# A change to a kernel

A Trainium2 kernel in raw Bass. Each change is traced through the code before it is run; then its result is given, and at the end why.

## The inputs

From the reference program:

~~~python
kernel_name = 'mk_conv_preact_d2_conv_nchw128_r2_3a5c0e'
~~~

The reference program's inputs, by name, type and shape:

~~~text
x: float32 [8, 64, 80, 80]
L0_conv_w_off: float32 [18, 64, 3, 3]
L0_conv_b_off: float32 [18]
L0_conv_w_conv: float32 [64, 64, 3, 3]
L0_conv_b_conv: float32 [64]
L1_conv_gamma: float32 [64]
L1_conv_beta: float32 [64]
L1_conv_w1: float32 [128, 64]
L1_conv_b1: float32 [128]
L1_conv_w2: float32 [64, 128]
L1_conv_b2: float32 [64]
~~~

## The kernel

This version passes the check below. Parts that the changes do not touch are left out, as marked.

~~~python
import itertools
from contextlib import ExitStack
import numpy as np
import concourse.bass as bass
from concourse import mybir
F32 = mybir.dt.float32
BF16 = mybir.dt.bfloat16
F16 = mybir.dt.float16
I32 = mybir.dt.int32
ALU = mybir.AluOpType
ACT = mybir.ActivationFunctionType
AX = mybir.AxisListType
N_IMG, C, H, W = 8, 64, 80, 80
PAIRS = N_IMG // 2
PX = H * W
P = 2 * C
TAPS = 9
GEN = 9
HID = 2 * C
HP, WP = H + 2, W + 2
BAND = 8
BANDS = H // BAND
BPX = BAND * W
TILES = BPX // 128
NT = BANDS * TILES
ROWS = 4
CPX = ROWS * W
CHUNKS = H // ROWS
# ... lines 29 to 34 stand in the diff
LN_SHIFT = 2.0 ** 30
# ... lines 36 to 43 stand in the diff
def constants():
    c = np.zeros((P, N_CONST), np.float32)
    def put(name, a):
        c[:a.shape[0], _COLS[name][0]:_COLS[name][1]] = a
# ... lines 48 to 50 left out
    row = np.arange(2 * OFFC)
    sel = np.zeros((P, 4))
# ... lines 53 to 57 left out
    blk = np.zeros((P, 32))
# ... lines 59 to 61 left out
    for name, part in (("hash_hi", code // 256 * 256), ("hash_lo", code % 256)):
        m = np.zeros((P, 32))
        m[k, k // C] = np.tile(part, 2)
        put(name, m)
# ... lines 66 to 79 stand in the diff
        self.eng, self.sem, self.base, self.n = eng, sem, 0, 0
    def link(self, ins):
        ins.then_inc(self.sem, 1)
        self.n += 1
        self.eng.wait_ge(self.sem, self.base + self.n)
# ... lines 85 to 87 left out
        self.per = per
    def end(self, iterations):
# ... lines 90 to 96 stand in the diff
        def sem(name):
            return ctx.enter_context(nc.semaphore(name))
        cst = sb("cst", [P, N_CONST])
        def const(name, rows=P):
            a, b = _COLS[name]
            return cst[0:rows, a:b]
# ... lines 103 to 110 left out
        vec = sb("vec", [P, 8])
        b_conv, gamma, beta, b1, b2 = (vec[:, k:k + 1] for k in range(5))
# ... lines 113 to 119 stand in the diff
        zbuf = sb("zbuf", [P, HP * WP])
        gat = sb("gat", [P, 2, TILES, 2, 2 * ENTRY])
# ... lines 122 to 127 left out
        hsum = sb("hsum", [P, 2, BAND * (W // 2)])
# ... lines 129 to 132 left out
        enh = sb("enh", [P, PX])
        at = 0
# ... lines 135 to 144 left out
        stats = sb("stats", [P, CHUNKS * 6])
        stats_a = sb("stats_a", [P, 16 * 6])
        sv = sb("sv", [P, 24])
        sa = sb("sa", [P, 24])
        pos = sb("pos", [P, NT * 2, 2])
        cell = sb("cell", [P, NT * 2, 2])
        tent = sb("tent", [P, 2, NT * 2, 2])
# ... lines 152 to 178 stand in the diff
        setup_dve = sem("setup_dve"); setup_pe = sem("setup_pe"); ready = sem("ready"); pool_zero = sem("pool_zero"); table_zero = sem("table_zero")
        x_in = [sem(f"x_in{k}") for k in range(2)]
        dve = sem("dve"); act_own = sem("act_own")
        grp_in = sem("grp_in"); grp_out = sem("grp_out"); ln_in = sem("ln_in"); ln_out = sem("ln_out")
        norm_a = sem("norm_a"); norm_b = sem("norm_b")
        g_ok = sem("g_ok"); z_ps = sem("z_ps"); z_sb = sem("z_sb"); t_ps = sem("t_ps"); tok_ok = sem("tok_ok")
        tok_out = [sem(f"tok_out{k}") for k in range(2)]
        z_shift = sem("z_shift"); off_ps = sem("off_ps"); idx_ok = sem("idx_ok")
        staged = [sem(f"staged{k}") for k in range(2)]
        gat_in = [sem(f"gat_in{k}") for k in range(2)]
        corners_ok = sem("corners_ok"); high_ok = sem("high_ok"); wtok_ok = sem("wtok_ok"); biased = sem("biased"); w_ps = sem("w_ps"); w_sb = sem("w_sb"); w_end = sem("w_end")
# ... lines 190 to 200 stand in the diff
        def sweep(eng, step, own=None, links=0):
            step(0, 0, 0, 0)
# ... lines 203 to 210 left out
        def rows(buf, first, n=BAND, width=W, col=0, wide=W):
            return buf[:, bass.ds(first * wide, n * wide)].rearrange("p (r w) -> p r w", w=wide)[:, :, col:col + width]
# ... lines 213 to 220 stand in the diff
                sp.dma_start(conv_raw[half * C:(half + 1) * C, :],
                             w_conv_d.rearrange("o c a b -> o (c a b)")).then_inc(w_in, 16)
                sp.dma_start(w1_raw[:, half, :], w1_d).then_inc(w_in, 16)
# ... lines 224 to 231 left out
            for q in range(PAIRS):
                for im in range(2):
                    a = im * IMG_ENTRIES
                    sp.dma_start(tables[q][a:a + W, 0:C], zbuf[0:W, 0:C]).then_inc(table_zero, 16)
                    sp.dma_start(tables[q][a + PX:a + PX + W, C:2 * C], zbuf[0:W, 0:C]).then_inc(table_zero, 16)
            for q in ROUNDS:
                cur, last, nxt = 0 <= q < PAIRS, q >= 1, q + 1 < PAIRS
                if last:
                    with sp.Fori(0, BANDS // 2) as i:
                        for u in range(2):
                            at = (i * 2 + u) * BPX
# ... lines 243 to 249 stand in the diff
                with sp.Fori(0, BANDS // 2) as i:
                    for u in range(2):
                        if nxt:
                            sp.wait_ge(tok_ok, AHEAD + BANDS * (q + 1) + i * 2 + u + 1)
# ... lines 254 to 263 left out
                if nxt:
                    sp.wait_ge(z_sb, AHEAD + CHUNKS * (q + 2))
                    for t in range(TAPS):
                        dy, dx = t // 3, t % 3
                        src = zbuf[t:2 * OFFC:TAPS, :].rearrange("p (h w) -> p h w", w=WP)[:, dy:dy + H, dx:dx + W]
                        sp.dma_start(zbuf[64 + t:64 + 2 * OFFC:TAPS, 0:PX].rearrange("p (h w) -> p h w", w=W), src)\
                          .then_inc(z_shift, 16)
                if cur:
                    for u in range(2):
                        sp.wait_ge(m_out[u], AHEAD + 16 * 3 * (BANDS // 2) * (q + 1))
# ... lines 274 to 279 stand in the diff
            for counter in (biased, z_ps, t_ps, wtok_ok, z_sb, tok_ok, w_sb, w_ps, x1_ok, m_ps, m_sb, feat_ok, h_sb, f_ps, y_ok, r_done, conv_ps, *tok_out, *m_out):
                pool.sem_inc(counter, AHEAD)
# ... lines 282 to 291 stand in the diff
                    pool.wait_ge(tok_out[k], AHEAD + 16 * 4 * (BANDS // 2) * (q + 1))
                before = (BANDS // 2) * q
# ... lines 294 to 307 left out
        def _(act):
# ... lines 309 to 316 left out
            for q in ROUNDS:
                cur, last, nxt = 0 <= q < PAIRS, q >= 1, q + 1 < PAIRS
                x = xb[q % 2]
                def relu(b, k):
# ... lines 321 to 324 left out
                    for im in range(2):
                        ins = nc.scalar.activation(hid[:, im, :], ps[:, 4 + im, 0:CPX], ACT.Relu, bias=b1)
                    ins.then_inc(h_sb, 1)
                def step(b, n, u, behind):
                    if last:
                        relu(b, 0)
                    if cur:
                        act.wait_ge(corners_ok, BANDS * q + b + 1)
                        act.wait_ge(w_ps, AHEAD + BANDS * q + b - 1)
                        act.wait_ge(c_in, 16)
# ... lines 335 to 341 stand in the diff
                    if cur:
# ... lines 343 to 350 left out
                        for im in range(2):
                            ins = nc.scalar.activation(wring[:, u, im, 1:1 + BAND, 1:1 + W], image[:, im], ACT.Copy)
# ... lines 353 to 376 left out
                with act.Fori(0, BANDS // 2) as i:
                    for u in range(2):
                        at = (i * 2 + u) * BPX
                        band = BANDS * q + i * 2 + u
                        band_a = BANDS * (q + 1) + i * 2 + u
                        if nxt:
# ... lines 383 to 392 stand in the diff
                            nc.scalar.activation(d_band[:, u, :], d_band[:, u, :], ACT.Abs)
                            nc.scalar.activation(s_band[:, u, :], src, ACT.Sign, bias=sv[:, 8:9], scale=sv[:, 7:8])
                            nc.scalar.activation(q_band[:, u, :], src, ACT.Square, bias=sv[:, 8:9], scale=sv[:, 7:8]).then_inc(feat_ok, 1)
# ... lines 396 to 402 left out
                        if cur:
                            nc.scalar.activation(enh[:, bass.ds(at, BPX)], src, ACT.Identity,
                                                 bias=sv[:, 16:17], scale=sv[:, 15:16]).then_inc(enh_ok, 1)
                            act.wait_ge(m_out[u], AHEAD + 16 * 3 * ((BANDS // 2) * q + i))
                            for k in range(2):
                                act.wait_ge(m_ps, AHEAD + 2 * band + k + 1)
                                act.wait_ge(c_in, 16)
                                nc.scalar.activation(m_band[:, u, k * CPX:(k + 1) * CPX], ps[0:96, 2 + k, 0:CPX],
                                                     ACT.Copy).then_inc(m_sb, 1)
# ... lines 412 to 427 stand in the diff
                    nc.scalar.activation(rn[:, 2], rn[:, 1], ACT.Exp, scale=-0.5).then_inc(r_act, 1)
                    act.wait_ge(r_dve, (before + i) * 5 + 4)
                    nc.scalar.activation(sel[:, 0], sim[:, :, :], ACT.Exp).then_inc(r_act, 1)
        @block.vector
        def _(v):
            own = Chain(v, dve)
            def link(ins):
                own.link(ins)
# ... lines 436 to 449 left out
            for o in range(2):
                link(nc.vector.tensor_scalar(sv[:, 22 + o:23 + o], sv[:, 20 + o:21 + o], 1.0 / TAPS, None, ALU.mult))
                link(nc.vector.tensor_scalar(grid_b[:, :, o], const("grid").rearrange("p (t o) -> p t o", o=2)[:, :, o],
                                             sv[:, 22 + o:23 + o], None, ALU.add))
# ... lines 454 to 459 stand in the diff
            link(nc.vector.scalar_tensor_tensor(out=conv_scale[:, 0:1], in0=conv_scale[:, 1:2], scalar=-1.0, in1=conv_scale[:, 0:1],
# ... lines 461 to 464 left out
            for a in range(2):
                ins = nc.vector.tensor_scalar(dup[:, :, a, :], conv_raw[0:C, :].rearrange("p (c t) -> p t c", t=TAPS),
# ... lines 467 to 495 left out
            for q in ROUNDS:
                cur, last, nxt = 0 <= q < PAIRS, q >= 1, q + 1 < PAIRS
                x, other = xb[q % 2], xb[(q + 1) % 2]
# ... lines 499 to 505 stand in the diff
                def output(b, k):
                    chunk = b * 2 + k
                    v.wait_ge(f_ps, AHEAD + CHUNKS * (q - 1) + chunk + 1)
# ... lines 509 to 520 stand in the diff
                                                 hs[:, :, 0, :], hs[:, :, 1, :], ALU.add))
# ... lines 522 to 551 left out
                if cur:
# ... lines 553 to 558 left out
                    nc.vector.tensor_copy(sv[:, 18:20], sv[:, 0:2]).then_inc(grp_in, 1)
                    link(nc.vector.tensor_copy(xd[:, 1:41, 0:42:41], xd[:, 1:41, 1:41:39]))
                    link(nc.vector.tensor_copy(xd[:, 0:42:41, :], xd[:, 1:41:39, :]))
                if nxt:
# ... lines 563 to 569 stand in the diff
                    link(nc.vector.bn_aggr(sa[:, 0:2], stats_a[:, :]))
# ... lines 571 to 591 left out
                    nc.vector.tensor_scalar(blk_r[:, :], const("blk"), sv[:, 7:8], None, ALU.mult).then_inc(norm_b, 1)
                    v.wait_ge(wtok_ok, AHEAD + BANDS * (q + 1))
                with v.Fori(0, BANDS // 2) as i:
                    if cur:
                        own.loop(i, 8)
                    for u in range(2):
                        band = BANDS * q + i * 2 + u
                        if cur:
# ... lines 600 to 607 left out
                            for a in range(2):
# ... lines 609 to 615 stand in the diff
                            v.wait_ge(tok_out[u], AHEAD + 16 * 4 * ((BANDS // 2) * (q + 1) + i))
                            nc.vector.tensor_copy(tok[:, u].rearrange("p t i c -> p (t i c)"),
                                                  flat[:, 6 * u * 512:6 * u * 512 + BPX]).then_inc(tok_ok, 1)
# ... lines 619 to 655 left out
                nc.vector.tensor_scalar(diag[:, 0:4], const("ident", 4)[:, 0:4], diag[:, 4:5], None, ALU.mult).then_inc(sm_dve, 1)
# ... lines 657 to 667 left out
                link(nc.vector.tensor_scalar(kmap[:], kmap[:], MAGIC, MAGIC, ALU.add, ALU.subtract))
# ... lines 669 to 707 stand in the diff
                    def rlink(ins):
                        k_own[0] += 1
                        ins.then_inc(r_own, 1)
# ... lines 711 to 730 stand in the diff
                    for _ in range(2):
                        rlink(nc.vector.tensor_tensor(rn[:, 3], rn[:, 2], rn[:, 2], ALU.mult))
                        rlink(nc.vector.tensor_tensor(rn[:, 3], rn[:, 3], rn[:, 0], ALU.mult))
                        rlink(nc.vector.tensor_scalar(rn[:, 3], rn[:, 3], -0.5, 1.5, ALU.mult, ALU.add))
# ... lines 735 to 776 stand in the diff
                pe.wait_ge(grp_in, n + 1)
                nc.tensor.matmul(ps[:, bank, 0:2], const("group"), t[:, 18:20], start=True, stop=True).then_inc(grp_out, 1)
            pe.wait_ge(c_in, 16)
            ident = const("ident")
            pe.wait_ge(ready, 1)
            for t in range(TAPS):
                ins = nc.tensor.transpose(ps[:, t // 8, (t % 8) * C:(t % 8 + 1) * C], conv_dup[:, t * P:(t + 1) * P],
# ... lines 784 to 787 left out
            nc.tensor.transpose(ps[:, 2, 0:C], w2_raw[:, :], const("ident", C)[:, 0:C]).then_inc(setup_pe, 1)
            pe.wait_ge(ready, 2)
            for q in ROUNDS:
# ... lines 791 to 877 left out
                if nxt:
                    pe.wait_ge(tok_ok, AHEAD + BANDS * (q + 2))
                    pe.wait_ge(z_shift, 16 * TAPS * (q + 2))
                    for n in range(NT):
                        ins = nc.tensor.matmul(ps[:, 6, 4 * n:4 * n + 4], zbuf[64:64 + 2 * OFFC, n * P:(n + 1) * P],
                                               cst[64:64 + 2 * OFFC, _COLS["selz"][0]:_COLS["selz"][1]], start=True, stop=True)
                    ins.then_inc(off_ps, 1)
                if not cur:
                    continue
                pe.wait_ge(sm_dve, 5 * q + 1)
                nc.tensor.transpose(ps[0:4, 7, 0:H], mm[:, 0:4], const("ident", H)[:, 0:H]).then_inc(sm_pe, 1)
# ... lines 889 to 923 stand in the diff
        "L1_conv_w1", "L1_conv_b1", "L1_conv_w2", "L1_conv_b2"]
def kernel(**inputs):
# ... lines 926 to 928 left out
    arrays, args = {}, []
    for name in _INS:
# ... lines 931 to 934 left out
        args.append(nc.dram_tensor(name, a.shape, F32, kind="ExternalInput").ap())
    arrays["consts"] = constants()
# ... lines 937 to 942 stand in the diff
    return r.results[0]["y"].reshape(N_IMG, C, H, W)
~~~

## The check

Each version is built for the chip and then run in the instruction-level simulator with its race detector on. The run must end, and the outputs must be finite and agree with the reference within bounds. A version can fail by a data race, a semaphore race, a deadlock, NaN or inf, wrong values, a read of memory that it has not written, or a refusal by the build. The simulator fills memory that was never written with NaN and refuses most reads of bytes that still belong to an earlier tile.

## Change 1, to the kernel above

~~~diff
--- before.py
+++ after.py
@@ -29,6 +29,11 @@
 EPS = 1e-5
 ENTRY = 2 * C
 IMG_ENTRIES = W + PX
+X0 = W + 1
+SEG = 16
+SPR = W // SEG
+SLOTS = P // SEG
+NSEG = H * SPR + SLOTS
 AHEAD = 64
 MAGIC = 12582912.0
 OFFC = 2 * TAPS
@@ -36,8 +41,8 @@
 _COLS = {}
 _n = 0
 for _name, _w in [("ident", P), ("group", P), ("selz", 4), ("grid", NT * 2), ("blk", 32), ("hash_hi", 32),
-                  ("hash_lo", 32), ("tri", H), ("pair", H), ("iota", H), ("hval", 1), ("one", 1),
-                  ("lower", GEN * GEN), ("rowmask", HP)]:
+                  ("hash_lo", 32), ("tri", H), ("pair", H), ("iota", NSEG), ("place", 1 + SPR), ("one", 1),
+                  ("lower", GEN * GEN), ("frame", HP)]:
     _COLS[_name] = (_n, _n + _w)
     _n += _w
 N_CONST = _n
@@ -66,14 +71,14 @@
     h = np.arange(H)
     put("tri", (h[:, None] < h[None, :]) * 1.0)
     put("pair", (h[:, None] == h[None, :]) * 1.0 + (h[:, None] + 1 == h[None, :]))
-    put("iota", np.tile(h, (P, 1)))
-    put("hval", h[:, None])
+    put("iota", np.tile(np.arange(NSEG), (P, 1)))
+    put("place", np.concatenate([h[:, None], np.tile(np.arange(SPR), (H, 1))], 1))
     put("one", np.ones((P, 1)))
     j = np.arange(GEN)
     put("lower", np.tile((j[None, :] < j[:, None]).reshape(1, -1) * 1.0, (P, 1)))
     m = np.ones((P, HP))
     m[:, [0, -1]] = 0.0
-    put("rowmask", m)
+    put("frame", m)
     return c
 class Chain:
     def __init__(self, eng, sem):
@@ -90,7 +95,7 @@
         assert self.n == self.per, (self.n, self.per)
         self.base, self.n = self.saved
         self.n += iterations * self.per
-def program(nc, x_d, w_off_d, b_off_d, w_conv_d, b_conv_d, gamma_d, beta_d, w1_d, b1_d, w2_d, b2_d, const_d, tables, sums, out_d):
+def program(nc, x_d, w_off_d, b_off_d, w_conv_d, b_conv_d, gamma_d, beta_d, w1_d, b1_d, w2_d, b2_d, const_d, tables, sums, kmap_d, out_d):
     with ExitStack() as ctx:
         def sb(name, shape, dt=F32):
             return ctx.enter_context(nc.sbuf_tensor(name, shape, dt))
@@ -113,7 +118,7 @@
         grid_b = sb("grid_b", [P, NT, 2])
         hash_lhs = sb("hash_lhs", [P, 2, 32], BF16)
         blk_bf = sb("blk_bf", [P, 32], BF16)
-        xb = [sb(f"xb{k}", [P, HP * W]) for k in range(2)]
+        xb = [sb(f"xb{k}", [P, X0 + PX + 2 * W]) for k in range(2)]
         g_band = sb("g_band", [P, 2, BPX])
         d_band = sb("d_band", [P, 2, BPX])
         m_band = sb("m_band", [96, 2, BPX])
@@ -152,27 +157,35 @@
         ent = sb("ent", [P, NT * 2])
         maps = sb("maps", [H, 4, 2, W])
         fl = sb("fl", [H, 2, 2, W])
-        kmap = sb("kmap", [H, 2, W])
-        kcol = sb("kcol", [H, 2, H])
+        kmap_px = sb("kmap_px", [H, W, 2])
+        kmap = kmap_px[:].rearrange("p w i -> p i w")
+        counts_b = sb("counts_b", [P, 2])
+        seg = sb("seg", [H, 5, SPR])
+        segi = sb("segi", [H, 2, 2, SPR])
+        place = sb("place", [H, 1 + SPR], BF16)
         mm = sb("mm", [H, 12])
         diag = sb("diag", [4, 8])
         ones4 = sb("ones4", [4, H])
-        hot = sb("hot", [H, H + 1])
-        lst = sb("lst", [1, H + 2], I32)
+        hot = sb("hot", [H, SPR, NSEG], BF16)
+        lst = sb("lst", [1, 2, NSEG], I32)
+        runs = sb("runs", [1, 2], I32)
         cum = sb("cum", [1, 2])
         blk_r = sb("blk_r", [P, 32])
-        grow = sb("grow", [P, 3, WP])
-        gsq = d_band[:].rearrange("p u n -> p (u n)")[:, GEN * W:GEN * W + 3 * WP].rearrange("p (a w) -> p a w", a=3)
-        prod = d_band[:].rearrange("p u n -> p (u n)")[:, 0:GEN * W].rearrange("p (j w) -> p j w", w=W)
-        rn = sb("rn", [H, 6, GEN, 2])
-        sim = sb("sim", [H, 2, GEN])
-        cmp = sb("cmp", [H, 2, 2, GEN, GEN])
-        sel = sb("sel", [H, 6, 2, GEN])
-        dent = sb("dent", [H, 2, 2])
-        wrep = m_band[0:H].rearrange("p u n -> p (u n)")[:, 0:GEN * P].rearrange("p (j i c) -> p j i c", j=GEN, i=2)
-        agg = hsum[:, 1, 0:2 * W].rearrange("p (a w) -> p a w", a=2)
+        patch = sb("patch", [P, SLOTS, 3, SEG + 2])
+        prod = d_band[:].rearrange("p u n -> p (u n)")[:, 0:GEN * P].rearrange("p (j w) -> p j w", w=P)
+        rn = sb("rn", [P, 6, GEN, 2])
+        sim = sb("sim", [P, 2, GEN])
+        cmp = sb("cmp", [P, 2, 2, GEN, GEN])
+        sel = sb("sel", [P, 6, 2, GEN])
+        dent = sb("dent", [P, 2, 2])
+        wrep = sb("wrep", [P, GEN, 2, C])
+        gsq = wrep[:].rearrange("p j i c -> p j (i c)")
+        agg = sb("agg", [P, 2, P])
         def windows(dy):
-            return bass.AP(grow[:].tensor, grow[:, dy, 0:1].offset, [list(grow[:].ap[0]), [1, 3], [1, W]])
+            return bass.AP(patch[:].tensor, patch[:, 0, dy, 0:1].offset,
+                           [list(patch[:].ap[0]), [1, 3], [3 * (SEG + 2), SLOTS], [1, SEG]])
+        def split_pixels(t):
+            return t.rearrange("p j (s w) -> p j s w", s=SLOTS)
         ps = ctx.enter_context(nc.psum_tensor("ps", [P, 8, 512], F32))
         flat = ps[:, :, :].rearrange("p b n -> p (b n)")
         c_in = sem("c_in"); w_in = sem("w_in")
@@ -190,11 +203,11 @@
         conv_ps = sem("conv_ps"); x1_ok = sem("x1_ok")
         d_ok = sem("d_ok"); feat_ok = sem("feat_ok"); m_ps = sem("m_ps"); m_sb = sem("m_sb"); enh_ok = sem("enh_ok")
         maps_in = sem("maps_in")
-        sm_pe = sem("sm_pe"); sm_dve = sem("sm_dve"); lst_ok = sem("lst_ok")
+        sm_pe = sem("sm_pe"); sm_dve = sem("sm_dve"); lst_ok = sem("lst_ok"); kmap_ok = sem("kmap_ok"); kmap_out = sem("kmap_out"); counts_in = sem("counts_in")
         r_act = sem("r_act"); r_dve = sem("r_dve"); r_pe = sem("r_pe"); r_own = sem("r_own"); r_done = sem("r_done")
         ln_r = sem("ln_r")
         h_ps = sem("h_ps"); h_sb = sem("h_sb"); f_ps = sem("f_ps"); y_ok = sem("y_ok")
-        y_out = sem("y_out"); r_done2 = sem("r_done2")
+        y_out = sem("y_out"); r_done2 = sem("r_done2"); r_rows = sem("r_rows"); r_placed = sem("r_placed")
         m_out = [sem(f"m_out{k}") for k in range(2)]
         block = ctx.enter_context(nc.Block())
         ROUNDS = range(-1, PAIRS + 1)
@@ -213,8 +226,8 @@
         @block.sync
         def _(sp):
             sp.dma_start(cst[:, :], const_d).then_inc(c_in, 16)
-            sp.dma_start(xb[0][:, W:W + PX], x_d[0]).then_inc(x_in[0], 16)
-            sp.dma_start(xb[1][:, W:W + PX], x_d[1]).then_inc(x_in[1], 16)
+            sp.dma_start(xb[0][:, X0:X0 + PX], x_d[0]).then_inc(x_in[0], 16)
+            sp.dma_start(xb[1][:, X0:X0 + PX], x_d[1]).then_inc(x_in[1], 16)
             for half in range(2):
                 sp.dma_start(w_off_raw[half * C:(half + 1) * C, :].rearrange("c (o t) -> c o t", t=TAPS),
                              w_off_d.rearrange("o c a b -> c o (a b)")).then_inc(w_in, 16)
@@ -243,7 +256,7 @@
                             sp.wait_ge(y_ok, AHEAD + CHUNKS * (q - 1) + (i * 2 + u) * 2 + 2)
                             sp.dma_start(out_d[q - 1][:, bass.ds(at, BPX)], enh[:, bass.ds(at, BPX)]).then_inc(y_out, 16)
                             if nxt:
-                                sp.dma_start(xb[(q + 1) % 2][:, bass.ds(at + W, BPX)], x_d[q + 1][:, bass.ds(at, BPX)])\
+                                sp.dma_start(xb[(q + 1) % 2][:, bass.ds(at + X0, BPX)], x_d[q + 1][:, bass.ds(at, BPX)])\
                                   .then_inc(x_in[(q + 1) % 2], 16)
                 if q == PAIRS:
                     continue
@@ -274,6 +287,20 @@
                     for k, (kind, shift) in enumerate(((0, 0), (1, 0), (2, 0), (1, 1))):
                         sp.dma_start(maps[0:H - shift, k], sums[kind][:, shift * W:PX].rearrange("i (h w) -> h i w", w=W))\
                           .then_inc(maps_in, 16)
+                    sp.wait_ge(kmap_ok, q + 1)
+                    sp.dma_start(kmap_d.rearrange("(h w) i -> h (w i)", w=W), kmap_px[:].rearrange("p w i -> p (w i)")).then_inc(kmap_out, 16)
+                    sp.wait_ge(lst_ok, q + 1)
+                    runs_here = sp.value_load(runs[0:1, 0:1], min_val=1, max_val=NSEG // SLOTS)
+                    before = sp.value_load(runs[0:1, 1:2], min_val=0, max_val=NSEG // SLOTS * PAIRS)
+                    sp.wait_ge(kmap_out, 16 * (q + 1))
+                    with sp.Fori(0, runs_here) as i:
+                        for slot in range(SLOTS):
+                            h = sp.value_load(lst[0:1, 0, bass.ds(i * SLOTS + slot, 1)], min_val=0, max_val=H - 1)
+                            g = sp.value_load(lst[0:1, 1, bass.ds(i * SLOTS + slot, 1)], min_val=0, max_val=SPR - 1)
+                            if slot == 0:
+                                sp.wait_ge(r_done, AHEAD + before + i)
+                            sp.dma_start(counts_b[slot * SEG:(slot + 1) * SEG, :],
+                                         kmap_d[bass.ds(h * W + g * SEG, SEG), :]).then_inc(counts_in, 16)
             sp.wait_ge(y_out, 16 * BANDS * PAIRS)
         @block.gpsimd
         def _(pool):
@@ -282,10 +309,10 @@
             nc.gpsimd.memset(zbuf[:, :], 0.0).then_inc(pool_zero, 1)
             nc.gpsimd.memset(wring[:], 0.0).then_inc(pool_zero, 1)
             nc.gpsimd.memset(zeros[:, :], 0.0).then_inc(pool_zero, 1)
-            nc.gpsimd.memset(grow[:, :, :], 0.0).then_inc(pool_zero, 1)
+            nc.gpsimd.memset(patch[:], 0.0).then_inc(pool_zero, 1)
             for k in range(2):
-                nc.gpsimd.memset(xb[k][:, 0:W], 0.0).then_inc(pool_zero, 1)
-                nc.gpsimd.memset(xb[k][:, W + PX:], 0.0).then_inc(pool_zero, 1)
+                nc.gpsimd.memset(xb[k][:, 0:X0], 0.0).then_inc(pool_zero, 1)
+                nc.gpsimd.memset(xb[k][:, X0 + PX:], 0.0).then_inc(pool_zero, 1)
             for q in range(PAIRS):
                 pool.wait_ge(idx_ok, q + 1)
                 for k in range(2):
@@ -335,7 +362,7 @@
                         nc.scalar.activation(wsplit[:, u, :, :, 0, :].rearrange("p t i c -> p (t i) c"),
                                              gat[:, u].rearrange("p t i (k c) -> p (t i) k c", k=2)[:, :, 0, 0:C],
                                              ACT.Copy).then_inc(high_ok, 1)
-                        xs = x[:, bass.ds(b * BPX + W, BPX)]
+                        xs = x[:, bass.ds(b * BPX + X0, BPX)]
                         nc.scalar.activation(xs, xs, ACT.Identity, bias=b_conv).then_inc(biased, 1)
                     if last:
                         relu(b, 1)
@@ -383,10 +410,10 @@
                             act.wait_ge(z_ps, AHEAD + 2 * (band_a - 1))
                             act.wait_ge(t_ps, AHEAD + band_a - 1)
                             act.wait_ge(c_in, 16)
-                            nc.scalar.activation(g_band[:, u, :], xb[(q + 1) % 2][:, bass.ds(at + W, BPX)], ACT.Identity,
+                            nc.scalar.activation(g_band[:, u, :], xb[(q + 1) % 2][:, bass.ds(at + X0, BPX)], ACT.Identity,
                                                  bias=sa[:, 8:9], scale=sa[:, 7:8]).then_inc(g_ok, 1)
                         if cur:
-                            src = x[:, bass.ds(at + W, BPX)]
+                            src = x[:, bass.ds(at + X0, BPX)]
                             act.wait_ge(m_ps, AHEAD + 2 * (band - 1))
                             act.wait_ge(d_ok, band + 1)
                             act.wait_ge(c_in, 16)
@@ -412,16 +439,21 @@
                 if not cur:
                     continue
                 act.wait_ge(lst_ok, q + 1)
-                count = act.value_load(lst[0:1, H:H + 1], min_val=1, max_val=H)
-                before = act.value_load(lst[0:1, H + 1:H + 2], min_val=0, max_val=H * PAIRS)
-                with act.Fori(0, count) as i:
-                    h = act.value_load(lst[0:1, bass.ds(i, 1)], min_val=0, max_val=H - 1)
+                runs_here = act.value_load(runs[0:1, 0:1], min_val=1, max_val=NSEG // SLOTS)
+                before = act.value_load(runs[0:1, 1:2], min_val=0, max_val=NSEG // SLOTS * PAIRS)
+                with act.Fori(0, runs_here) as i:
                     act.wait_ge(r_done, AHEAD + before + i)
-                    act.wait_ge(lst_ok, q + 1)
-                    nc.scalar.activation(grow[:, :, 1:1 + W], rows(x, h, 3), ACT.Identity,
-                                         bias=sv[:, 8:9], scale=sv[:, 7:8]).then_inc(r_act, 1)
+                    for slot in range(SLOTS):
+                        h = act.value_load(lst[0:1, 0, bass.ds(i * SLOTS + slot, 1)], min_val=0, max_val=H - 1)
+                        g = act.value_load(lst[0:1, 1, bass.ds(i * SLOTS + slot, 1)], min_val=0, max_val=SPR - 1)
+                        act.wait_ge(lst_ok, q + 1)
+                        ins = nc.scalar.activation(patch[:, slot], x[:, bass.ds(h * W + g * SEG + X0 - W - 1, 3 * W)].rearrange(
+                            "p (r w) -> p r w", w=W)[:, :, 0:SEG + 2], ACT.Identity, bias=sv[:, 8:9], scale=sv[:, 7:8])
+                    ins.then_inc(r_act, 1)
                     act.wait_ge(r_dve, (before + i) * 5 + 1)
-                    nc.scalar.activation(gsq[:, :, :], grow[:, :, :], ACT.Square).then_inc(r_act, 1)
+                    for dy in range(3):
+                        ins = nc.scalar.activation(split_pixels(gsq[:, 3 * dy:3 * dy + 3]), windows(dy), ACT.Square)
+                    ins.then_inc(r_act, 1)
                     act.wait_ge(r_dve, (before + i) * 5 + 3)
                     nc.scalar.activation(rn[:, 1], rn[:, 0], ACT.Ln, scale=LN_SHIFT).then_inc(ln_r, 1)
                     act.wait_ge(ln_r, before + i + 1)
@@ -454,6 +486,7 @@
             link(nc.vector.tensor_copy(hash_lhs[:, 0, :], const("hash_hi")))
             link(nc.vector.tensor_copy(hash_lhs[:, 1, :], const("hash_lo")))
             link(nc.vector.tensor_copy(blk_bf[:, :], const("blk")))
+            link(nc.vector.tensor_copy(place[:, :], const("place", H)))
             link(nc.vector.tensor_copy(ident_h[:, :], const("ident")))
             link(nc.vector.tensor_reduce(conv_scale[:, 0:1], conv_raw[:, :], AX.X, ALU.max))
             link(nc.vector.tensor_reduce(conv_scale[:, 1:2], conv_raw[:, :], AX.X, ALU.min))
@@ -499,7 +532,7 @@
                 def residual(b, k):
                     chunk = b * 2 + k
                     v.wait_ge(conv_ps, AHEAD + CHUNKS * q + chunk + 1)
-                    xs = x[:, bass.ds(chunk * CPX + W, CPX)]
+                    xs = x[:, bass.ds(chunk * CPX + X0, CPX)]
                     v.wait_ge(biased, AHEAD + BANDS * q + b + 1)
                     nc.vector.scalar_tensor_tensor(out=xs, in0=ps[:, 2 + k, 0:CPX], scalar=conv_scale[:, 2:3], in1=xs,
                                                    op0=ALU.mult, op1=ALU.add).then_inc(x1_ok, 1)
@@ -509,12 +542,12 @@
                     y = enh[:, bass.ds(chunk * CPX, CPX)]
                     link(nc.vector.scalar_tensor_tensor(out=y, in0=ps[:, 6 + k, 0:CPX], scalar=b2, in1=y,
                                                         op0=ALU.add, op1=ALU.add))
-                    nc.vector.tensor_tensor(y, y, other[:, bass.ds(chunk * CPX + W, CPX)], ALU.add).then_inc(y_ok, 1)
+                    nc.vector.tensor_tensor(y, y, other[:, bass.ds(chunk * CPX + X0, CPX)], ALU.add).then_inc(y_ok, 1)
                 def measure(b):
                     v.wait_ge(x1_ok, AHEAD + CHUNKS * q + b * 2 + 2)
                     for k in range(2):
-                        nc.vector.bn_stats(stats[:, bass.ds((b * 2 + k) * 6, 6)], x[:, bass.ds((b * 2 + k) * CPX + W, CPX)])
-                    img = x[:, bass.ds(b * BPX + W, BPX)].rearrange("p (n b) -> p n b", b=2)
+                        nc.vector.bn_stats(stats[:, bass.ds((b * 2 + k) * 6, 6)], x[:, bass.ds((b * 2 + k) * CPX + X0, CPX)])
+                    img = x[:, bass.ds(b * BPX + X0, BPX)].rearrange("p (n b) -> p n b", b=2)
                     link(nc.vector.tensor_tensor(hsum[:, 0, :], img[:, :, 0], img[:, :, 1], ALU.add))
                     hs = hsum[:, 0, :].rearrange("p (h a w) -> p h a w", a=2, w=W // 2)
                     link(nc.vector.tensor_tensor(xd[:, bass.ds(b * (BAND // 2) + 1, BAND // 2), 1:41],
@@ -563,7 +596,7 @@
                     v.wait_ge(x_in[(q + 1) % 2], 16 * (1 + BANDS * ((q + 1) // 2)))
                     with v.Fori(0, 4) as i:
                         for k in range(4):
-                            ins = nc.vector.bn_stats(stats_a[:, bass.ds((i * 4 + k) * 6, 6)], other[:, bass.ds((i * 4 + k) * 400 + W, 400)])
+                            ins = nc.vector.bn_stats(stats_a[:, bass.ds((i * 4 + k) * 6, 6)], other[:, bass.ds((i * 4 + k) * 400 + X0, 400)])
                         own.loop(i, 1)
                         link(ins)
                         own.end(4)
@@ -609,7 +642,7 @@
                                 link(nc.vector.scalar_tensor_tensor(out=db[:, :, :, a], in0=up[:, u, :, 1:41], scalar=3.0,
                                                                     in1=up[:, u, :, 2 * a:2 * a + 40], op0=ALU.mult, op1=ALU.add))
                             nc.vector.scalar_tensor_tensor(out=d_band[:, u, :], in0=d_band[:, u, :], scalar=-1.0 / 64,
-                                                           in1=x[:, bass.ds((i * 2 + u) * BPX + W, BPX)], op0=ALU.mult,
+                                                           in1=x[:, bass.ds((i * 2 + u) * BPX + X0, BPX)], op0=ALU.mult,
                                                            op1=ALU.add).then_inc(d_ok, 1)
                         if nxt:
                             v.wait_ge(t_ps, AHEAD + BANDS * (q + 1) + i * 2 + u + 1)
@@ -669,39 +702,52 @@
                 link(nc.vector.tensor_scalar(kmap[:], kmap[:], 0.0, None, ALU.max))
                 link(nc.vector.tensor_scalar(fl[:, 0], fl[:, 0], 0.9, None, ALU.is_gt))
                 link(nc.vector.tensor_tensor(kmap[:], kmap[:], fl[:, 0], ALU.mult))
-                link(nc.vector.tensor_scalar(kmap[:], kmap[:], 1.0, float(GEN), ALU.add, ALU.min))
+                nc.vector.tensor_scalar(kmap[:], kmap[:], 1.0, float(GEN), ALU.add, ALU.min).then_inc(kmap_ok, 1)
+                v.wait_ge(kmap_ok, q + 1)
                 link(nc.vector.tensor_scalar(fl[:, 0], kmap[:], 1.0, None, ALU.is_gt))
                 link(nc.vector.tensor_scalar(fl[:, 1], maps[:, 2], 1e-20, None, ALU.is_lt))
                 link(nc.vector.tensor_tensor(fl[:, 0], fl[:, 0], fl[:, 1], ALU.max))
                 code, below = maps[:, 1], maps[:, 3]
+                def mark_both():
+                    for a in range(2):
+                        link(nc.vector.tensor_tensor(fl[:, 0, :, a:W - 1 + a], fl[:, 0, :, a:W - 1 + a], fl[:, 1, :, 0:W - 1], ALU.max))
+                def mark_segments(n):
+                    link(nc.vector.tensor_reduce(segi[:, n], fl[:, 0].rearrange("p i (s w) -> p i s w", w=SEG), AX.X, ALU.max))
+                    return nc.vector.tensor_tensor(seg[:, n], segi[:, n, 0], segi[:, n, 1], ALU.max)
                 link(nc.vector.tensor_tensor(fl[:, 1, :, 0:W - 1], code[:, :, 0:W - 1], code[:, :, 1:W], ALU.is_equal))
-                link(nc.vector.tensor_tensor(fl[:, 0, :, 0:W - 1], fl[:, 0, :, 0:W - 1], fl[:, 1, :, 0:W - 1], ALU.max))
-                link(nc.vector.tensor_reduce(mm[:, 0:1], fl[:, 0].rearrange("p i w -> p (i w)"), AX.X, ALU.max))
+                mark_both()
+                link(mark_segments(0))
                 link(nc.vector.tensor_tensor(fl[:, 0], code, below, ALU.is_equal))
                 for a, b in ((0, 1), (1, 0)):
                     link(nc.vector.tensor_tensor(fl[:, 1, :, 0:W - 1], code[:, :, a:W - 1 + a], below[:, :, b:W - 1 + b], ALU.is_equal))
-                    link(nc.vector.tensor_tensor(fl[:, 0, :, 0:W - 1], fl[:, 0, :, 0:W - 1], fl[:, 1, :, 0:W - 1], ALU.max))
-                nc.vector.tensor_reduce(mm[:, 1:2], fl[:, 0].rearrange("p i w -> p (i w)"), AX.X, ALU.max).then_inc(sm_dve, 1)
+                    mark_both()
+                mark_segments(1).then_inc(sm_dve, 1)
                 v.wait_ge(sm_pe, 5 * q + 3)
-                link(nc.vector.tensor_copy(kcol[:].rearrange("p i h -> p (i h)"), ps[0:H, 7, 0:2 * H]))
-                nc.vector.tensor_scalar(hot[:, H:H + 1], ps[0:H, 7, 2 * H:2 * H + 1], 1.0, None, ALU.min).then_inc(sm_dve, 1)
+                nc.vector.tensor_scalar(seg[:, 2], ps[0:H, 7, 0:SPR], 1.0, None, ALU.min).then_inc(sm_dve, 1)
                 v.wait_ge(sm_dve, 5 * q + 4)
                 v.wait_ge(sm_pe, 5 * q + 4)
-                link(nc.vector.tensor_copy(mm[:, 2:3], ps[0:H, 7, 0:1]))
-                nc.vector.tensor_scalar(hot[:, 0:H], const("iota", H), mm[:, 2:3], hot[:, H:H + 1], ALU.is_equal, ALU.mult)\
-                    .then_inc(sm_dve, 1)
+                link(nc.vector.tensor_reduce(seg[:, 3, 0:1], ps[0:H, 7, 0:SPR], AX.X, ALU.add))
+                for n in range(1, SPR):
+                    link(nc.vector.tensor_tensor(seg[:, 3, n:n + 1], seg[:, 3, n - 1:n], seg[:, 2, n - 1:n], ALU.add))
+                for n in range(SPR):
+                    ins = nc.vector.tensor_scalar(hot[:, n, :], const("iota", H), seg[:, 3, n:n + 1], seg[:, 2, n:n + 1],
+                                                  ALU.is_equal, ALU.mult)
+                ins.then_inc(sm_dve, 1)
                 v.wait_ge(sm_pe, 5 * q + 5)
-                link(nc.vector.tensor_copy(lst[:, 0:H], ps[0:1, 7, 0:H]))
-                link(nc.vector.tensor_scalar(lst[:, H:H + 1], ps[0:1, 7, H:H + 1], 1.0, None, ALU.max))
-                link(nc.vector.tensor_copy(lst[:, H + 1:H + 2], cum[:, 0:1]))
-                link(nc.vector.tensor_copy(cum[:, 1:2], lst[:, H:H + 1]))
+                link(nc.vector.tensor_copy(lst[:, 0], ps[0:1, 7, 0:NSEG]))
+                link(nc.vector.tensor_copy(lst[:, 1], ps[0:1, 6, 0:NSEG]))
+                link(nc.vector.tensor_reduce(cum[:, 1:2], ps[0:1, 5, 0:SPR], AX.X, ALU.add))
+                link(nc.vector.tensor_scalar(cum[:, 1:2], cum[:, 1:2], (SLOTS - 1) / 2, 1.0 / SLOTS, ALU.add, ALU.mult))
+                link(nc.vector.tensor_scalar(cum[:, 1:2], cum[:, 1:2], MAGIC, MAGIC, ALU.add, ALU.subtract))
+                link(nc.vector.tensor_scalar(cum[:, 1:2], cum[:, 1:2], 1.0, None, ALU.max))
+                link(nc.vector.tensor_copy(runs[:, 0:1], cum[:, 1:2]))
+                link(nc.vector.tensor_copy(runs[:, 1:2], cum[:, 0:1]))
                 nc.vector.tensor_tensor(cum[:, 0:1], cum[:, 0:1], cum[:, 1:2], ALU.add).then_inc(lst_ok, 1)
                 v.wait_ge(lst_ok, q + 1)
-                count = v.value_load(lst[0:1, H:H + 1], min_val=1, max_val=H)
-                before = v.value_load(lst[0:1, H + 1:H + 2], min_val=0, max_val=H * PAIRS)
+                runs_here = v.value_load(runs[0:1, 0:1], min_val=1, max_val=NSEG // SLOTS)
+                before = v.value_load(runs[0:1, 1:2], min_val=0, max_val=NSEG // SLOTS * PAIRS)
                 v.wait_ge(enh_ok, BANDS * (q + 1))
-                with v.Fori(0, count) as i:
-                    h = v.value_load(lst[0:1, bass.ds(i, 1)], min_val=0, max_val=H - 1)
+                with v.Fori(0, runs_here) as i:
                     row = before + i
                     LINKS = 25
                     k_own = [0]
@@ -711,20 +757,29 @@
                         v.wait_ge(r_own, row * LINKS + k_own[0])
                     v.wait_ge(r_act, row * 4 + 1)
                     v.wait_ge(lst_ok, q + 1)
-                    nc.vector.tensor_tensor(grow[:, :, 1:1 + W], grow[:, :, 1:1 + W],
-                                            const("rowmask")[:, bass.ds(h, 3)].unsqueeze(2).broadcast_to([P, 3, W]),
-                                            ALU.mult).then_inc(r_dve, 1)
+                    for slot in range(SLOTS):
+                        h = v.value_load(lst[0:1, 0, bass.ds(i * SLOTS + slot, 1)], min_val=0, max_val=H - 1)
+                        g = v.value_load(lst[0:1, 1, bass.ds(i * SLOTS + slot, 1)], min_val=0, max_val=SPR - 1)
+                        nc.vector.tensor_tensor(patch[:, slot], patch[:, slot],
+                                                const("frame")[:, bass.ds(h, 3)].unsqueeze(2).broadcast_to([P, 3, SEG + 2]),
+                                                ALU.mult).then_inc(r_rows, 1)
+                    for slot in range(SLOTS):
+                        g = v.value_load(lst[0:1, 1, bass.ds(i * SLOTS + slot, 1)], min_val=0, max_val=SPR - 1)
+                        v.wait_ge(r_rows, row * SLOTS + slot + 1)
+                        ins = nc.vector.tensor_tensor(patch[:, slot], patch[:, slot],
+                                                      const("frame")[:, bass.ds(g * SEG, SEG + 2)].unsqueeze(1).broadcast_to([P, 3, SEG + 2]),
+                                                      ALU.mult)
+                    ins.then_inc(r_dve, 1)
                     v.wait_ge(r_dve, row * 5 + 1)
-                    center = grow[:, 1, 1:1 + W]
+                    center = patch[:, :, 1, 1:1 + SEG]
                     for dy in range(3):
-                        win = windows(dy)
-                        ins = nc.vector.tensor_tensor(prod[:, 3 * dy:3 * dy + 3, :], win,
-                                                      center.unsqueeze(1).broadcast_to([P, 3, W]), ALU.mult)
+                        ins = nc.vector.tensor_tensor(split_pixels(prod[:, 3 * dy:3 * dy + 3, :]), windows(dy),
+                                                      center.unsqueeze(1).broadcast_to([P, 3, SLOTS, SEG]), ALU.mult)
                     ins.then_inc(r_dve, 1)
                     v.wait_ge(r_pe, row * 2 + 1)
-                    dots = ps[0:H, 6, 0:2 * GEN]
+                    dots = ps[:, 6, 0:2 * GEN]
                     rlink(nc.vector.tensor_copy(rn[:, 5].rearrange("p j i -> p (j i)"), dots))
-                    nc.vector.tensor_scalar(rn[:, 0].rearrange("p j i -> p (j i)"), ps[0:H, 6, 2 * GEN:4 * GEN], 1e-24, None,
+                    nc.vector.tensor_scalar(rn[:, 0].rearrange("p j i -> p (j i)"), ps[:, 6, 2 * GEN:4 * GEN], 1e-24, None,
                                             ALU.max).then_inc(r_dve, 1)
                     v.wait_ge(r_act, row * 4 + 3)
                     rlink(nc.vector.tensor_scalar(rn[:, 2], rn[:, 2], LN_SHIFT ** 0.5, None, ALU.mult))
@@ -735,42 +790,49 @@
                         rlink(nc.vector.tensor_tensor(rn[:, 2], rn[:, 2], rn[:, 3], ALU.mult))
                     rlink(nc.vector.tensor_tensor(rn[:, 4], rn[:, 5], rn[:, 2], ALU.mult))
                     nc.vector.tensor_tensor(sim[:].rearrange("p i j -> p j i"), rn[:, 4],
-                                            rn[:, 2, GEN // 2, :].unsqueeze(1).broadcast_to([H, GEN, 2]), ALU.mult).then_inc(r_dve, 1)
+                                            rn[:, 2, GEN // 2, :].unsqueeze(1).broadcast_to([P, GEN, 2]), ALU.mult).then_inc(r_dve, 1)
                     v.wait_ge(r_dve, row * 5 + 4)
-                    s_i = sim[:].unsqueeze(2).broadcast_to([H, 2, GEN, GEN])
-                    s_j = sim[:].unsqueeze(3).broadcast_to([H, 2, GEN, GEN])
+                    s_i = sim[:].unsqueeze(2).broadcast_to([P, 2, GEN, GEN])
+                    s_j = sim[:].unsqueeze(3).broadcast_to([P, 2, GEN, GEN])
                     rlink(nc.vector.tensor_tensor(cmp[:, 0], s_i, s_j, ALU.is_gt))
                     rlink(nc.vector.tensor_tensor(cmp[:, 1], s_i, s_j, ALU.is_equal))
-                    low = const("lower", H)
+                    low = const("lower")
                     for im in range(2):
                         rlink(nc.vector.tensor_tensor(cmp[:, 1, im].rearrange("p a b -> p (a b)"),
                                                       cmp[:, 1, im].rearrange("p a b -> p (a b)"), low, ALU.mult))
                     rlink(nc.vector.tensor_tensor(cmp[:, 0], cmp[:, 0], cmp[:, 1], ALU.add))
                     rlink(nc.vector.tensor_reduce(sel[:, 1], cmp[:, 0], AX.X, ALU.add))
+                    v.wait_ge(counts_in, 16 * SLOTS * (row + 1))
                     rlink(nc.vector.tensor_tensor(sel[:, 2], sel[:, 1],
-                                                  kcol[:, :, bass.ds(h, 1)].broadcast_to([H, 2, GEN]), ALU.is_lt))
+                                                  counts_b[:, :].unsqueeze(2).broadcast_to([P, 2, GEN]), ALU.is_lt))
                     v.wait_ge(r_act, row * 4 + 4)
                     rlink(nc.vector.tensor_tensor(sel[:, 3], sel[:, 2], sel[:, 0], ALU.mult))
                     rlink(nc.vector.tensor_reduce(dent[:, 0], sel[:, 3], AX.X, ALU.add))
                     rlink(nc.vector.tensor_scalar(dent[:, 1], dent[:, 0], 1e-8, None, ALU.add))
                     rlink(nc.vector.reciprocal(dent[:, 0], dent[:, 1]))
-                    rlink(nc.vector.tensor_tensor(sel[:, 4], sel[:, 3], dent[:, 0].unsqueeze(2).broadcast_to([H, 2, GEN]), ALU.mult))
+                    rlink(nc.vector.tensor_tensor(sel[:, 4], sel[:, 3], dent[:, 0].unsqueeze(2).broadcast_to([P, 2, GEN]), ALU.mult))
                     nc.vector.tensor_copy(wrep[:].rearrange("p j i c -> p i j c"),
-                                          sel[:, 4].unsqueeze(3).broadcast_to([H, 2, GEN, C])).then_inc(r_dve, 1)
+                                          sel[:, 4].unsqueeze(3).broadcast_to([P, 2, GEN, C])).then_inc(r_dve, 1)
                     v.wait_ge(r_pe, row * 2 + 2)
                     for dy in range(3):
-                        win = windows(dy)
-                        ins = nc.vector.tensor_tensor(prod[:, 3 * dy:3 * dy + 3, :],
-                                                      ps[:, dy, 0:3 * W].rearrange("p (j w) -> p j w", w=W), win, ALU.mult)
+                        ins = nc.vector.tensor_tensor(split_pixels(prod[:, 3 * dy:3 * dy + 3, :]),
+                                                      split_pixels(ps[:, dy, 0:3 * P].rearrange("p (j w) -> p j w", w=P)), windows(dy), ALU.mult)
                         if dy == 2:
                             rlink(ins)
                     rlink(nc.vector.tensor_reduce(agg[:, 0], prod[:].rearrange("p j w -> p w j"), AX.X, ALU.add))
                     assert k_own[0] == LINKS, k_own
                     v.wait_ge(lst_ok, q + 1)
-                    nc.vector.tensor_scalar(agg[:, 1], center, sv[:, 14:15], beta, ALU.mult, ALU.add).then_inc(r_done2, 1)
+                    nc.vector.tensor_scalar(agg[:, 1].rearrange("p (s w) -> p s w", s=SLOTS), center, sv[:, 14:15], beta,
+                                            ALU.mult, ALU.add).then_inc(r_done2, 1)
                     v.wait_ge(r_done2, row + 1)
-                    v.wait_ge(lst_ok, q + 1)
-                    nc.vector.tensor_tensor(enh[:, bass.ds(h * W, W)], agg[:, 0], agg[:, 1], ALU.add).then_inc(r_done, 1)
+                    for slot in range(SLOTS):
+                        h = v.value_load(lst[0:1, 0, bass.ds(i * SLOTS + slot, 1)], min_val=0, max_val=H - 1)
+                        g = v.value_load(lst[0:1, 1, bass.ds(i * SLOTS + slot, 1)], min_val=0, max_val=SPR - 1)
+                        if slot:
+                            v.wait_ge(r_placed, row * (SLOTS - 1) + slot)
+                        px = slice(slot * SEG, (slot + 1) * SEG)
+                        ins = nc.vector.tensor_tensor(enh[:, bass.ds(h * W + g * SEG, SEG)], agg[:, 0, px], agg[:, 1, px], ALU.add)
+                        ins.then_inc(r_placed if slot < SLOTS - 1 else r_done, 1)
         @block.tensor
         def _(pe):
             def group_mean(n, t, bank):
@@ -889,35 +951,35 @@
                 pe.wait_ge(sm_dve, 5 * q + 2)
                 nc.tensor.matmul(ps[0:H, 7, 0:4], ones4[:, :], diag[:, 0:4], start=True, stop=True).then_inc(sm_pe, 1)
                 pe.wait_ge(sm_dve, 5 * q + 3)
-                for im in range(2):
-                    nc.tensor.transpose(ps[0:H, 7, im * H:(im + 1) * H], kmap[:, im, :], const("ident", H)[:, 0:H])
-                nc.tensor.matmul(ps[0:H, 7, 2 * H:2 * H + 1], const("ident", H)[:, 0:H], mm[:, 0:1], start=True, stop=False, skip_group_check=True)
-                nc.tensor.matmul(ps[0:H, 7, 2 * H:2 * H + 1], const("pair", H), mm[:, 1:2], start=False, stop=True, skip_group_check=True)\
-                    .then_inc(sm_pe, 1)
+                nc.tensor.matmul(ps[0:H, 7, 0:SPR], const("ident", H)[:, 0:H], seg[:, 0], start=True, stop=False)
+                nc.tensor.matmul(ps[0:H, 7, 0:SPR], const("pair", H), seg[:, 1], start=False, stop=True).then_inc(sm_pe, 1)
                 pe.wait_ge(sm_dve, 5 * q + 4)
-                nc.tensor.matmul(ps[0:H, 7, 0:1], const("tri", H), hot[:, H:H + 1], start=True, stop=True).then_inc(sm_pe, 1)
+                nc.tensor.matmul(ps[0:H, 7, 0:SPR], const("tri", H), seg[:, 2], start=True, stop=True).then_inc(sm_pe, 1)
                 pe.wait_ge(sm_dve, 5 * q + 5)
-                nc.tensor.matmul(ps[0:1, 7, 0:H], const("hval", H), hot[:, 0:H], start=True, stop=True)
-                nc.tensor.matmul(ps[0:1, 7, H:H + 1], const("one", H), hot[:, H:H + 1], start=True, stop=True).then_inc(sm_pe, 1)
+                for n in range(SPR):
+                    nc.tensor.matmul(ps[0:1, 7, 0:NSEG], place[:, 0:1], hot[:, n, :], start=(n == 0), stop=(n == SPR - 1))
+                for n in range(SPR):
+                    nc.tensor.matmul(ps[0:1, 6, 0:NSEG], place[:, 1 + n:2 + n], hot[:, n, :], start=(n == 0), stop=(n == SPR - 1))
+                nc.tensor.matmul(ps[0:1, 5, 0:SPR], const("one", H), seg[:, 2], start=True, stop=True).then_inc(sm_pe, 1)
                 pe.wait_ge(lst_ok, q + 1)
-                count = pe.value_load(lst[0:1, H:H + 1], min_val=1, max_val=H)
-                before = pe.value_load(lst[0:1, H + 1:H + 2], min_val=0, max_val=H * PAIRS)
-                with pe.Fori(0, count) as i:
+                runs_here = pe.value_load(runs[0:1, 0:1], min_val=1, max_val=NSEG // SLOTS)
+                before = pe.value_load(runs[0:1, 1:2], min_val=0, max_val=NSEG // SLOTS * PAIRS)
+                with pe.Fori(0, runs_here) as i:
                     row = before + i
                     pe.wait_ge(r_act, row * 4 + 2)
                     pe.wait_ge(r_dve, row * 5 + 2)
                     pe.wait_ge(lst_ok, q + 1)
                     for j in range(GEN):
-                        nc.tensor.matmul(ps[0:H, 6, 2 * j:2 * j + 2], prod[:, j, :], const("blk")[:, 0:2], start=True, stop=True)
+                        nc.tensor.matmul(ps[:, 6, 2 * j:2 * j + 2], prod[:, j, :], const("blk")[:, 0:2], start=True, stop=True)
                     for j in range(GEN):
-                        ins = nc.tensor.matmul(ps[0:H, 6, 2 * GEN + 2 * j:2 * GEN + 2 * j + 2], gsq[:, j // 3, j % 3:j % 3 + W],
+                        ins = nc.tensor.matmul(ps[:, 6, 2 * GEN + 2 * j:2 * GEN + 2 * j + 2], gsq[:, j, :],
                                                const("blk")[:, 0:2], start=True, stop=True)
                     ins.then_inc(r_pe, 1)
                     pe.wait_ge(r_dve, row * 5 + 5)
                     pe.wait_ge(lst_ok, q + 1)
                     for j in range(GEN):
-                        ins = nc.tensor.matmul(ps[:, j // 3, (j % 3) * W:(j % 3 + 1) * W], wrep[:, j].rearrange("p i c -> p (i c)"),
-                                               const("ident", H)[:, 0:H], start=True, stop=True)
+                        ins = nc.tensor.matmul(ps[:, j // 3, (j % 3) * P:(j % 3 + 1) * P], wrep[:, j].rearrange("p i c -> p (i c)"),
+                                               ident, start=True, stop=True)
                     ins.then_inc(r_pe, 1)
                     pe.wait_ge(r_done, AHEAD + row + 1)
 _INS = ["x", "L0_conv_w_off", "L0_conv_b_off", "L0_conv_w_conv", "L0_conv_b_conv", "L1_conv_gamma", "L1_conv_beta",
@@ -937,6 +999,7 @@
     args.append(nc.dram_tensor("consts", (P, N_CONST), F32, kind="ExternalInput").ap())
     args.append([nc.dram_tensor(f"table{q}", (2 * IMG_ENTRIES, ENTRY), F32).ap() for q in range(PAIRS)])
     args.append(nc.dram_tensor("sums", (3, 2, PX), F32).ap())
+    args.append(nc.dram_tensor("kmap_d", (PX, 2), F32).ap())
     out = nc.dram_tensor("y", (PAIRS, P, PX), F32, kind="ExternalOutput").ap()
     program(nc, *args, out)
     r = run(nc, [arrays], core_ids=[0])
~~~

### Trace

1. The hunks in order.
   - Constants: `NSEG = 80*5 + 8 = 408`, `SLOTS` 8, `SPR` 5, `X0` 81. `iota` widens, `place` is new, and `frame` replaces `rowmask`.
   - `xb` becomes 81 + 6400 + 160 = 6641 wide, and every printed `+ W` offset becomes `+ X0`.
   - New or resized buffers include `kmap_px`, `counts_b`, `seg`, `segi`, `place`, `hot`, `lst`, `runs`, `patch`, `wrep`/`gsq`, `agg`. The 128-pixel `prod` stays in `d_band`.
   - New semaphores: `kmap_ok`, `kmap_out`, `counts_in`, `r_rows`, `r_placed`.
   - SP gains a DRAM round trip for counts. ACT fills eight patches per run. DVE marks segments, builds the list, masks and places. PE uses banks 5, 6 and 7 for the list, then 6 and 0–2 for runs.
   - `kmap_d` is added in DRAM.

2. Does the patch address the right pixels? The start is `h*W + g*SEG + X0 - W - 1` = 80h + 16g. Pixel (h-1, 16g-1) sits at 81 + 80(h-1) + 16g - 1, the same number. For h=79, g=4 the slice starts at 6384 and ends at 6624, inside 6641. Pad columns 0–80 and 6481–6640 are cleared by the two memsets, so no unwritten bytes are read.

3. Do the masks cover the wrapped pixels? `frame` is zero at 0 and 81. Row slice `ds(h,3)` zeroes row -1 at h=0 and row 80 at h=79. Column slice `ds(g*16,18)` begins at the zero for g=0; for g=4 it is 64..81 and ends at the other zero. The second pass waits `r_rows` at row*8+slot+1, and each row gives eight increments, so each read after write is covered.

4. Marking. For an equality between w and w+1, `mark_both` sets both columns, including a pair at 15/16 across segments. The `pair` matmul gives seg[m] + seg[m-1], so the row below is marked in the same column segments. Diagonals mark both w and w+1, a superset of what is needed. `fl[:,1,:,W-1]` is not read by `mark_both`. Row 79 of `maps[:,3]` is not filled by the shifted DMA; its initialisation is not printed, and the previous code read that row as well.

5. List building. `seg[:,3,0]` is the total over rows above, and columns 1–4 add the preceding flags through linked instructions. Each live segment has its own position 0..399. `hot` is 0/1, and `place` holds at most 79, exact in bf16; both matmul operands are bf16. The output is 408 fp32 = 1632 B, inside one 2 KiB bank. The five matmuls start only at n=0 and stop at n=4, with no other start in that bank between them. Bank 6 takes g and bank 5 takes the counts.

6. Run count: (c + 3.5)/8 rounded. c=0 gives 0, raised to 1; c=1 gives 0.56 → 1; c=8 gives 1.44 → 1; c=9 gives 1.56 → 2; c=400 gives 50.4 → 50. List reads reach at most index 407 even at 51 runs. Padding slots read h=0, g=0 and recompute that segment identically; the write to `enh` is a replacement, so repeats do no harm.

7. Bank 5 is new to the list stage. Could another engine still be reading it? The printed relu reads `ps[:, 4 + im]` and increments `h_sb`; the waits on it stand in left-out lines. The PE list matmuls follow `sm_dve` 5q+5, after `maps` were loaded behind all of `m_out`. DVE reads the list results in banks 5, 6 and 7 only after `sm_pe` 5q+5, and PE goes on only after `lst_ok`. No printed line opens a conflict.

8. The counts path. DVE writes `kmap`, increments `kmap_ok`, and SP waits q+1 before storing. SP then waits `kmap_out` 16(q+1) before loading. The 16 pixels of a slot land on partitions 16·slot..+15, which matches `split_pixels` columns used as matmul output partitions. Do eight DMAs on one semaphore let a wait pass early? The Trainium skill on DMA warns that intermediate counts prove nothing. DVE waits 128(row+1), the full total, and the next run's eight are issued only after `r_done` reaches AHEAD+row+1. For row 0 that is 128; for row 1, 256. The wait has only one possible set of increments.

9. Reuse across images. DVE rewrites `kmap_px` and `lst` only after the last `counts_in`. That follows SP's `kmap_out` wait and all its `value_load`s, and the `runs` minimum of 1 guarantees one pass. The next store into `kmap_d` follows `kmap_ok` q+2, itself after those loads landed. ACT's and PE's loads precede `r_act` and `r_pe`, which DVE has also waited for.

10. Could SP's new blocking cycle? SP waits `kmap_ok`, `lst_ok` and `r_done`. The last thing DVE needs from SP before `kmap_ok` is `maps_in`, and it is issued earlier. Row 0 needs AHEAD + before, already met by pool's `sem_inc` or the prior rows. In the row, DVE waits for counts SP issues without needing that row's completion. No cycle is visible.

11. Run body. `wrep` and `gsq` share bytes: ACT squares into them, PE reads, DVE waits `r_pe` 2row+1 and overwrites, PE reads again, and ACT waits `r_done` before the next squares. PE's second batch precedes `r_pe` 2row+2, which DVE waits for before `r_done`. `prod` takes 9*128 = 1152 of 1280 floats. Weights take 3*128 = 384 columns in each of banks 0–2, and the single-matmul groups there do not accumulate. `r_act` stays at 4, `r_dve` at 5, `r_pe` at 2, links at 25: two copy/scale, six Newton, one product, six rank, one compare, five softmax, one product, one reduce is 23.

12. Correction to step 11: the link lines around the Newton loop are partly hidden. The loop prints four per pass, eight in all, making 25. The assert holds.

13. Placement. `r_placed` gets seven increments per row, and slot s waits row*7+s: slot 1 waits 1, slot 7 waits 7, row 1 slot 1 waits 8. `r_done` comes from slot 7, which has waited for the other seven. `agg` is read after `r_done2`, and `agg[:,0]` is linked.

14. Operand rules. Windows have three free dimensions, as `cmp` had. Each VectorE op has one PSUM operand at most. The changed matmul outputs start at partition 0.

15. Space. `hot` adds about 3.8 KB, `wrep` 4.6, `lst` 2.9, constants 1.3, `agg` 1.0, `patch` 0.7, `xb` 0.6, `kcol` frees 0.6: roughly 14 KB per partition. The printed large buffers do not show that 208 KiB is exceeded, and the remaining sizes are left out, so the total cannot be formed.

16. No fault follows from the printed lines. The riskiest new access is DVE's read of `counts_b`, closed by `v.wait_ge(counts_in, 16 * SLOTS * (row + 1))` with SP's `r_done` wait. Unprinted space is the main remaining risk. The forecast is a pass.

Verdict before the run: it passes the check (chance of passing: 77 in 100).

### Result

The version passed the check.

## Why change 1 passed

A near version failed with a data race:

~~~text
RaceCondition: Single-core race (core 0)
WRITE(enh) without proper synchronization with prior op WRITE(enh) which is DVE instruction #430, but this WRITE is only synchronized with DVE instructions through #424.
Prior Instruction I-7517 : DVE TensorTensor out=[dt.float32@enh_set:R[DVE_tmp_7526][[6400, 128], [1, 16]]] in=[dt.float32@agg_set+80:[[256, 128], [1, 16]], dt.float32@agg_set+208:[[256, 128], [1, 16]]] op=AluOpType.add 
Current Instruction I-7547 : DVE TensorTensor out=[dt.float32@enh_set:R[DVE_tmp_7556][[6400, 128], [1, 16]]] in=[dt.float32@agg_set+96:[[256, 128], [1, 16]], dt.float32@agg_set+224:[[256, 128], [1, 16]]] op=AluOpType.add 
~~~

From that version to this one:

~~~diff
--- before.py
+++ after.py
@@ -208,5 +208,5 @@
         ln_r = sem("ln_r")
         h_ps = sem("h_ps"); h_sb = sem("h_sb"); f_ps = sem("f_ps"); y_ok = sem("y_ok")
-        y_out = sem("y_out"); r_done2 = sem("r_done2"); r_rows = sem("r_rows")
+        y_out = sem("y_out"); r_done2 = sem("r_done2"); r_rows = sem("r_rows"); r_placed = sem("r_placed")
         m_out = [sem(f"m_out{k}") for k in range(2)]
         block = ctx.enter_context(nc.Block())
@@ -829,8 +829,9 @@
                         h = v.value_load(lst[0:1, 0, bass.ds(i * SLOTS + slot, 1)], min_val=0, max_val=H - 1)
                         g = v.value_load(lst[0:1, 1, bass.ds(i * SLOTS + slot, 1)], min_val=0, max_val=SPR - 1)
-                        v.wait_ge(lst_ok, q + 1)
+                        if slot:
+                            v.wait_ge(r_placed, row * (SLOTS - 1) + slot)
                         px = slice(slot * SEG, (slot + 1) * SEG)
                         ins = nc.vector.tensor_tensor(enh[:, bass.ds(h * W + g * SEG, SEG)], agg[:, 0, px], agg[:, 1, px], ALU.add)
-                    ins.then_inc(r_done, 1)
+                        ins.then_inc(r_placed if slot < SLOTS - 1 else r_done, 1)
         @block.tensor
         def _(pe):
~~~

The easiest place to break is the last write. A run now places eight segments into `enh` with eight VectorE writes at register-held offsets, where the old kernel made one. Spare list slots read h=0, g=0, so several slots can name the same bytes.

The line that orders them is `v.wait_ge(r_placed, row * (SLOTS - 1) + slot)`. Slots 0 to 6 increment `r_placed` and slot 7 increments `r_done`. In row 0, slot 1 waits for 1 and slot 7 for 7; in row 1, slot 1 waits for 8.

The near version had `v.wait_ge(lst_ok, q + 1)` there, already met before the loop, and only the last slot incremented anything. The message names two such writes: I-7517 reads `agg_set+80` (80/16 = slot 5) and I-7547 reads `agg_set+96` (slot 6). The prior write is DVE instruction #430, and the current write was synchronised only with DVE instructions through #424.

The rule fits the message: two writes on one engine that can name the same bytes of `enh` need a wait or an explicit drain between them. Whether this pair held equal addresses or the checker took the register offset as possibly overlapping is not shown. Harm on a chip: not run.

The trace in hindsight. The forecast was right. Step 13 decided it: seven `r_placed` increments per row, slot s waiting row*7+s, and slot 7 raising `r_done`.

Step 12 is false in "the link lines around the Newton loop are partly hidden": all four `rlink` lines are printed, three in the loop head and the fourth as diff context. Its total stands: 2+8+1+6+1+5+1+1 = 25, against step 11's "six Newton" and 23.

Step 6's "repeats do no harm" holds for the values; the ordering of those repeated writes is what step 13 supplies, and the closing step named `counts_b` as riskiest instead.

Steps 4 (row 79 of `maps`), 7 (bank 5) and 15 (space) rested partly on left-out lines. The pass settles these for the build and simulator.

To carry over. When one VectorE write at a register-held offset is split into several that can name the same bytes, check that a wait covering the write before it, or an explicit drain, stands ahead of each, above all where padding entries can repeat an address.
